# A change to a kernel

A Trainium2 kernel in raw Bass for eight cores. Each change is traced through the code before it is run; then its result is given, and at the end why.

## The inputs

From the reference program:

~~~python
kernel_name = 'mk_adaln_d1_jaxref_r8_7ec6e3'
~~~

The reference program's inputs, by name, type and shape, before any split over the cores:

~~~text
L0_attn_hidden_states: float32 [4, 1024, 256]
L0_attn_W_qkv: float32 [256, 8192]
L0_attn_W_z: float32 [256, 4096]
L0_attn_W_b: float32 [256, 32]
L0_attn_W_a: float32 [256, 32]
L0_attn_conv_w: float32 [8192, 4]
L0_attn_conv_b: float32 [8192]
L0_attn_dt_bias: float32 [32]
L0_attn_A_log: float32 [32]
L0_attn_norm_gamma: float32 [128]
L0_attn_W_out: float32 [4096, 256]
L0_ffn_w_gate_up: float32 [2048, 256]
L0_ffn_w_down: float32 [256, 1024]
L0_c: float32 [4, 256]
L0_wmod: float32 [256, 1536]
~~~

## The kernel

This version passes the check below. Parts that the changes do not touch are left out, as marked.

~~~python
from contextlib import ExitStack
from typing import NamedTuple
import numpy as np
import concourse.bass as bass
from concourse import mybir
F32 = mybir.dt.float32
BF16 = mybir.dt.bfloat16
ALU = mybir.AluOpType
ACT = mybir.ActivationFunctionType
CORES = 8
P = 128
BATCH, SEQ, D = 4, 1024, 256
KH, VH = 16, 32
C = 128
NC = 4
TOK = C * NC
HALVES = SEQ // TOK
NCC = HALVES * NC
KD = D // P
KEY_DIM = KH * P
# ... lines 21 to 24 left out
NU = 2 * NC
BL = 32
NBL = C // BL
SB = 16
NSB = C // SB
SOLVE_OPS = 2 * (SB - 1)
# ... lines 31 to 36 stand in the diff
VEC = (0, 1, 3, 4)
ITEMS = HALVES * KH
POOL_SETUP = 14
WC = KD * 2 * P + 2 * D
class Item(NamedTuple):
    n: int
    @property
    def full(self):
        return self.n % HALVES == 1
    @property
    def f(self):
        return self.n // HALVES
    @property
    def k(self):
        return self.n // HALVES
    @property
    def p(self):
        return self.n % 2
    @property
    def w(self):
        return self.f % 2
    @property
    def r(self):
        return self.n % RING
    @property
    def l(self):
        return self.n % 3
    @property
    def m(self):
        return self.n // 2
    @property
    def half(self):
        return self.n % HALVES
    @property
    def first(self):
        return 0 if self.full else 1
    def before(self, of_prefix, of_full):
        return of_prefix * (self.n - self.f) + of_full * self.f
    def part(self, i):
        return self.before(3, 4) + i - self.first + 1
    def tap(self, i, j):
        return self.before(9, 12) + 3 * (i - self.first) + j
def adaln_block(nc, x, has_prefix, w_qkv, w_ba_in, w_c, conv_in, dt_bias, a_log, gamma, w_gu, w_down, cond, w_mod, out):
    ctx = ExitStack()
    def sb(name, shape, dt=F32):
        return ctx.enter_context(nc.sbuf_tensor(name, shape, dt))
    def sem(name):
        return ctx.enter_context(nc.semaphore(name))
    def need(eng, sem, value):
        if value > 0:
            eng.wait_ge(sem, value)
    with ctx:
        mask_incl = sb("mask_incl", [P, P])
        mask_after = sb("mask_after", [P, P])
        ident = sb("ident", [P, P])
# ... lines 92 to 97 left out
        conv_par = sb("conv_par", [P, KH, 4, 5])
        w_ba = sb("w_ba", [P, KD, 2 * VH])
        dt_b = sb("dt_b", [P, VH])
        neg_exp_a = sb("neg_exp_a", [P, VH])
# ... lines 102 to 107 left out
        ht = [sb(f"ht{t}", [P, KD, TOK]) for t in range(HALVES)]
        stats = sb("stats", [P, NCC + NC, 6])
        mean_var = sb("mean_var", [P, NCC + NC, 2])
        rstd = sb("rstd", [P, NCC + NC])
        table = sb("table", [P, 5, NCC, VH])
        states = sb("states", [P, KH, 2 * P])
        tails = sb("tails", [P, KH, 4, TAIL])
# ... lines 115 to 121 left out
        pt = [sb(f"pt{r}", [P, NU, C]) for r in range(RING)]
        vs_all = sb("vs", [P, RING, NU, P])
        vs = [vs_all[:, r, :, :] for r in range(RING)]
        sca = [sb(f"sca{r}", [P, 8 * NC]) for r in range(RING)]
        lt = [sb(f"lt{l}", [P, NU, C]) for l in range(3)]
# ... lines 127 to 133 stand in the diff
        vt = sb("vt", [P, 2, TOK])
        ff_th = vt
        dec = sb("dec", [P, NU, C])
        kkm = sb("kkm", [P, NC, C])
        kqm = sb("kqm", [P, NC, C])
# ... lines 139 to 159 left out
        gt = sb("gt", [P, 2, P])
        got = sb("got", [P, 2, P])
        def flat(t):
            return t[:, :, :].rearrange("p a b -> p (a b)")
# ... lines 164 to 170 stand in the diff
        wgu_t = flat(cv_th).rearrange("p (k o) -> p k o", k=KD)
        wd_t = flat(raw)[:, 0:NI * D].rearrange("p (i d) -> p i d", i=NI)
        cond_rows = tmpq
        gate_sign = flat(lt[2])[:, 0:2 * D].rearrange("p (g d) -> p g d", g=2)
        au, th_b = (flat(lt[2])[:, 512 + i * NCC * VH:512 + (i + 1) * NCC * VH].rearrange("p (c h) -> p c h", c=NCC)
                    for i in range(2))
        a_abs, a_exp = (flat(kqm)[:, i * NCC * VH:(i + 1) * NCC * VH].rearrange("p (c h) -> p c h", c=NCC) for i in range(2))
# ... lines 178 to 183 stand in the diff
        X, Q, V, J = R = [ctx.enter_context(nc.psum_tensor(name, [P, 512], F32)) for name in ("x_", "q_", "v_", "j_")]
        names = """pool_setup in_small in_cond in_wmod in_x0 in_x1 in_x1_again in_ffn in_conv scratch_zero bank_zero
# ... lines 186 to 194 stand in the diff
        t16_ready q0_done q0_ready t32_done t32_ready
        mdiag t64_diag q1_done q1_ready m12_done t21_done m12_ready t21_ready q2_done q2_ready m2_done minv_ready
        s_masked ks_done qs_done r_ready tq_ready w_done ue_ready u_ready su_done pu_done s_upd o_ready
        z_done z_ready sg_ready og_ready sq_acc rr_eps rr_ready gt_ready gtr_done got_ready y_done"""
        S = {n: sem(n) for n in names.split()}
        wa_in, wc_in = [S["wa0"], S["wa1"]], [S["wc0"], S["wc1"]]
        def slots(slot):
            def item(n):
                return Item(n) if 0 <= n < ITEMS else None
            for t in range(ITEMS + 5):
                slot(*(item(t - stage) for stage in range(6)))
        def full(item):
            return item is not None and item.full
        def unit(h, c):
            return h * NC + c
        def scalar_of(a, which, c, h):
            return table[:, which, a.half * NC + c, 2 * a.k + h:2 * a.k + h + 1]
        block = ctx.enter_context(nc.Block())
        @block.sync
        def _(sp):
            sp.dma_start(xp, x[0]).then_inc(S["in_x0"], 16)
            sp.dma_start(cond_t[:, :], cond).then_inc(S["in_cond"], 16)
            sp.dma_start(w_mods, w_mod).then_inc(S["in_wmod"], 16)
            sp.dma_start(xt, x[1]).then_inc(S["in_x1"], 16)
            sp.dma_start(w_ba[:, :, :], w_ba_in).then_inc(S["in_small"], 16)
            with nc.allow_non_contiguous_dma(reason="small vectors, once"):
                sp.dma_start(gamma_c[:, :], gamma.rearrange("(p a) -> p a", a=1)).then_inc(S["in_small"], 16)
                sp.dma_start(prefix_flag[:, :], has_prefix).then_inc(S["in_small"], 16)
            sp.dma_start(dt_b[:, :], dt_bias.rearrange("(a h) -> a h", a=1).to_broadcast([P, VH])).then_inc(S["in_small"], 16)
            sp.dma_start(neg_exp_a[:, :], a_log.rearrange("(a h) -> a h", a=1).to_broadcast([P, VH])).then_inc(S["in_small"], 16)
            def load_wa(a):
                need(sp, S["proj_done"], (a.n - 1) * 4)
                sp.dma_start(wa[a.p][:, :, :], w_qkv[a.k]).then_inc(wa_in[a.p], 16)
            load_wa(Item(0))
            sp.dma_start(conv_par[:, :, :, :], conv_in).then_inc(S["in_conv"], 16)
            sp.wait_ge(S["pool_setup"], POOL_SETUP)
            sp.dma_start(t_scr, minv[0][0:NU * NBL, :, :].rearrange("p u i -> p (u i)")).then_inc(S["scratch_zero"], 16)
            sp.wait_ge(S["scratch_zero"], 16)
            def diagonal(b):
# ... lines 234 to 239 stand in the diff
                need(sp, S["lb_in"], n * 32)
                for b in range(NBL):
                    sp.dma_start(l_scr.rearrange("(u b) (j i) -> b j u i", b=NBL, i=BL)[b],
                                 lt[s.l][diagonal(b), :, diagonal(b)]).then_inc(S["lb_out"], 16)
                sp.wait_ge(S["lb_out"], (n + 1) * 16 * NBL)
                need(sp, S["solve_step"], (n - 1) * SOLVE_OPS)
                for half in range(2):
                    ps, hs = half_blocks(half)
                    sp.dma_start(blocks[s.p][ps, :].rearrange("u (j i) -> u j i", i=SB),
                                 l_scr.rearrange("u (j i) -> u j i", i=BL)[:, hs, hs]).then_inc(S["lb_in"], 16)
            def solved_back(v):
                n = v.n
                sp.wait_ge(S["solve_step"], (n + 1) * SOLVE_OPS)
                need(sp, S["t16_in"], n * 16)
                for half in range(2):
                    ps, hs = half_blocks(half)
                    sp.dma_start(t_scr.rearrange("u (c i) -> u c i", i=BL)[:, hs, hs],
                                 tinv[v.p][ps, :].rearrange("u (c i) -> u c i", i=SB)).then_inc(S["tb_out"], 16)
                sp.wait_ge(S["tb_out"], (n + 1) * 32)
                need(sp, S["t16_ready"], n)
                need(sp, S["t32_done"], n)
                sp.dma_start(t16t[:, :, :], t_scr.rearrange("(u b) (c i) -> (b c) u i", b=NBL, i=BL)).then_inc(S["t16_in"], 16)
            def load_wc(d):
                need(sp, S["y_done"], (d.f - 1) * NC)
                sp.dma_start(wc[d.w][:, :], w_c[d.k]).then_inc(wc_in[d.w], 16)
            def slot(a, s, v, d, c, o):
                if v is not None:
# ... lines 267 to 272 stand in the diff
                    blocks_out(a)
            slots(slot)
            sp.wait_ge(S["silu_done"], 7 * KH)
            sp.dma_start(wgu_t, w_gu).then_inc(S["in_ffn"], 16)
            sp.dma_start(wd_t, w_down).then_inc(S["in_ffn"], 16)
            sp.wait_ge(S["pu_done"], (KH - 1) * NC)
            sp.dma_start(xt, x[1]).then_inc(S["in_x1_again"], 16)
            sp.wait_ge(S["out_stored"], 16)
        @block.gpsimd
        def _(pool):
# ... lines 283 to 289 left out
            setup(pool.memset(ident[:, :], 0.0))
            setup(pool.memset(ones[:, :], 1.0), True)
            setup(pool.affine_select(out=ident[:, :], in_=ident[:, :], compare_op=ALU.not_equal, fill=1.0,
                                     base=0, pattern=[[-1, P]], channel_multiplier=1))
            for m in (mask_incl, mask_after):
                setup(pool.memset(m[:, :], 1.0))
            setup(pool.memset(eye_blocks[:, :], 0.0), True)
            setup(pool.affine_select(out=mask_incl[:, :], in_=mask_incl[:, :], compare_op=ALU.is_ge, fill=0.0,
                                     base=0, pattern=[[1, P]], channel_multiplier=-1))
            setup(pool.affine_select(out=mask_after[:, :], in_=mask_after[:, :], compare_op=ALU.is_gt, fill=0.0,
# ... lines 300 to 312 left out
            for t in range(HALVES):
                deviations(t, t * NC, (t + 1) * NC)
            pool.wait_ge(S["thb_ready"], 1)
            pool.tensor_scalar(table[:, BETA, :, :], th_b[:, :, :], 0.5, 0.5, ALU.mult, ALU.add).then_inc(S["beta_ready"], 1)
# ... lines 317 to 320 left out
            def head(a):
                pool.wait_ge(S["conv_tap"], a.before(9, 12))
                if a.full:
                    pool.wait_ge(S["tail_saved"], a.k + 1)
# ... lines 325 to 337 stand in the diff
                                   ALU.mult, ALU.mult).then_inc(S["tail_saved"], 1)
            def key_scalars(s):
                n, r = s.n, s.r
# ... lines 341 to 358 left out
                cs = slice(s.half * NC, (s.half + 1) * NC)
                for h in range(2):
                    pool.tensor_tensor(sca[r][:, NAA + h * NC:NAA + (h + 1) * NC], rk2[:, 2 * NC:3 * NC],
                                       table[:, BETA, cs, 2 * s.k + h], ALU.mult).then_inc(S["sc_ready"], 1)
                pool.wait_ge(S["sc_ready"], n * 2 + 2)
                for h in range(2):
                    pool.tensor_tensor(sca[r][:, NAR + h * NC:NAR + (h + 1) * NC], sca[r][:, NAA + h * NC:NAA + (h + 1) * NC],
                                       table[:, EXP_REST, cs, 2 * s.k + h], ALU.mult).then_inc(S["scal_k"], 1)
            def query_scalars(s):
# ... lines 368 to 378 left out
                cs = slice(s.half * NC, (s.half + 1) * NC)
                for h in range(2):
                    pool.tensor_tensor(sca[r][:, EGQ + h * NC:EGQ + (h + 1) * NC], sca[r][:, RQ:RQ + NC],
                                       table[:, EXP_G, cs, 2 * s.k + h], ALU.mult).then_inc(S["scq_ready"], 1)
# ... lines 383 to 411 left out
            def slot(a, s, v, d, c, o):
                if full(o):
                    step(o, 3)
                if a is not None:
                    head(a)
                if full(c):
# ... lines 418 to 424 stand in the diff
                    mask_state(c)
                if a is not None and not a.full:
                    save_tail(a)
# ... lines 428 to 438 left out
            deviations(HALVES, NCC, NCC + NC)
        @block.scalar
        def _(act):
# ... lines 442 to 444 left out
            act.activation(neg_exp_a[:, :], neg_exp_a[:, :], ACT.Exp).then_inc(S["a_decay"], 1)
            def modulate(t, dst, banks, v):
                act.wait_ge(S["mod_ready"], 3)
                for k in range(KD):
                    act.wait_ge(S["ht_psum"], t * KD + k + 1)
                    act.activation(dst[:, k, :], banks[k][:, :], ACT.Identity, bias=mod_t[:, v, k:k + 1],
                                   scale=mod_t[:, v + 1, k:k + 1]).then_inc(S["ht_ready"], 1)
            for t in range(HALVES):
                modulate(t, ht[t], R[2 * t:2 * t + 2], 0)
            ba = PB[0][:, :].rearrange("p (c h) -> p c h", c=NCC)
            act.wait_ge(S["ba_done"], 1)
            act.wait_ge(S["au_ready"], 1)
            act.activation(th_b[:, :, :], ba[:, :, 0:VH], ACT.Tanh, scale=0.5).then_inc(S["thb_ready"], 1)
            act.activation(a_abs, au[:, :, :], ACT.Abs).then_inc(S["abs_ready"], 1)
            act.wait_ge(S["abs_ready"], 1)
            act.activation(a_exp, a_abs, ACT.Exp, scale=-1.0).then_inc(S["aexp_ready"], 1)
# ... lines 461 to 463 left out
            act.wait_ge(S["cum_done"], 1)
            act.activation(table[:, EXP_G:EXP_ALL, :, :].rearrange("p e c h -> p (e c h)"), PB[1][:, :], ACT.Exp
                           ).then_inc(S["exp_ready"], 1)
            act.activation(table[:, EXP_ALL, :, :].rearrange("p c h -> p (c h)"), R[2][:, 0:NCC * VH], ACT.Exp
                           ).then_inc(S["exp_ready"], 1)
            act.wait_ge(S["in_conv"], 16)
            def evacuate(a, i):
                act.wait_ge(S["proj_done"], a.n * 4 + i + 1)
                if a.n > 0:
                    front = Item(a.n - 1)
                    act.wait_ge(S["silu_done"], front.part(max(i, front.first)))
                    if i == 0:
                        act.wait_ge(S["tail_saved"], a.n - a.f)
                if i < a.first:
                    act.activation(raw[:, i, TOK:TOK + TAIL], PB[i % 2][:, 0:TAIL], ACT.Copy).then_inc(S["raw_in"], 1)
                    return
# ... lines 480 to 491 stand in the diff
                act.wait_ge(S["conv_tap"], a.tap(i, 3))
                act.activation(th[:, i, :], cv[:, i, :], ACT.Tanh, scale=0.5).then_inc(S["th_ready"], 1)
            def k_rows(s):
# ... lines 495 to 497 left out
                act.activation(ktok[s.r][:, :, :], PB[1][:, :].rearrange("p (c i) -> p c i", c=NC), ACT.Copy
# ... lines 499 to 505 left out
            def k_products(s):
                act.wait_ge(S["kk_done"], s.n + 1)
                need(act, S["lt_ready"], s.n * NU)
                act.activation(kkm[:, :, :], PB[0][:, :].rearrange("p (c i) -> p c i", c=NC), ACT.Copy
                               ).then_inc(S["kkm_ready"], 1)
            def q_sums(s):
                act.wait_ge(S["qt_done"], s.f + 1)
                need(act, S["scal_q"], s.f * 3)
                for c in range(NC):
                    act.activation(squares[:, :, :], PB[0][:, c * P:(c + 1) * P].rearrange("p (a b) -> p a b", a=NC), ACT.Square,
                                   accum_out=sums[:, c:c + 1]).then_inc(S["ssq_ready"], 1)
                    act.wait_ge(S["ssq_ready"], s.f * NC + c + 1)
            def v_rows(s, h):
# ... lines 519 to 522 left out
                for c in range(NC):
                    act.activation(vs[r][:, unit(h, c), :], PB[h][:, c * P:(c + 1) * P], ACT.Copy,
                                   scale=sca[r][:, NK + c:NK + c + 1]).then_inc(S["vs_ready"], 1)
            def blocks_of(bank, rows=slice(0, P)):
                return bank[rows, 0:NU * BL].rearrange("p (u i) -> p u i", u=NU)
            def joined32(d):
                act.wait_ge(S["t32_done"], d.n + 1)
                need(act, S["q1_done"], d.n)
                act.activation(t32[:, :, :], blocks_of(J), ACT.Copy).then_inc(S["t32_ready"], 1)
# ... lines 532 to 537 left out
            def coupling32(d):
                act.wait_ge(S["q1_done"], d.n + 1)
                need(act, S["t21_done"], d.n)
                act.activation(q1s[:, :, :], blocks_of(J), ACT.Copy).then_inc(S["q1_ready"], 1)
# ... lines 542 to 547 left out
            def lower64(d):
                act.wait_ge(S["t21_done"], d.n + 1)
                act.activation(t64[BL:64, :, 0:BL], blocks_of(J, slice(BL, 64)), ACT.Copy).then_inc(S["t21_ready"], 1)
# ... lines 551 to 571 left out
            def new_values(c, j):
# ... lines 573 to 576 left out
                for h in range(2):
                    e = NAR + h * NC + j
                    act.activation(us_end[:, h, :], X[:, (2 + h) * P:(3 + h) * P], ACT.Copy, scale=sca[c.r][:, e:e + 1]
                                   ).then_inc(S["ue_ready"], 1)
                if c.full:
                    need(act, S["pu_done"], c.f * NC + j)
                    for h in range(2):
                        e = NAA + h * NC + j
                        act.activation(us[:, h, :], X[:, (2 + h) * P:(3 + h) * P], ACT.Copy, scale=sca[c.r][:, e:e + 1]
# ... lines 586 to 593 left out
            def flush(c, j):
                act.wait_ge(S["gtr_done"], c.f * NC + j + 1)
                need(act, S["y_done"], c.f * NC + j)
                act.activation(got[:, :, :], V[:, 0:2 * P].rearrange("p (h i) -> p h i", h=2), ACT.Copy,
                               scale=gamma_c[:, 0:1]).then_inc(S["got_ready"], 1)
            def slot(a, s, v, d, c, o):
# ... lines 600 to 622 left out
                    decayed_q(c, 3)
                if a is not None:
                    tanh(a, 1)
                if d is not None:
# ... lines 627 to 638 stand in the diff
                    flush(o, 3)
                if full(c):
                    flush(c, 0)
                    square_sums(c, 2)
# ... lines 643 to 673 left out
            modulate(HALVES, ht[1], R[0:2], 2)
            for i in range(NI):
                bank = PB[0] if i % 2 == 0 else R[2]
# ... lines 677 to 682 left out
        def _(dve):
            def layernorm(src, dst, t):
# ... lines 685 to 691 left out
                for c in range(NC):
                    e = t * NC + c
                    dve.tensor_scalar(dst[:, c, :], src[:, c, :], mean_var[:, e, 0:1], rstd[:, e:e + 1], ALU.subtract, ALU.mult
# ... lines 695 to 706 left out
            for t, (name, src) in enumerate((("in_x0", xp), ("in_x1", xt))):
                dve.wait_ge(S[name], 16)
                layernorm(src, hn[t], t)
# ... lines 710 to 717 left out
            ba = PB[0][:, :].rearrange("p (c h) -> p c h", c=NCC)
            dve.wait_ge(S["ba_done"], 1)
            dve.tensor_tensor(au[:, :, :], ba[:, :, VH:2 * VH], dt_b[:, :].unsqueeze(1).to_broadcast([P, NCC, VH]), ALU.add
                              ).then_inc(S["au_ready"], 1)
            dve.wait_ge(S["aln_ready"], 1)
            dve.wait_ge(S["au_ready"], 1)
            dve.scalar_tensor_tensor(out=au[:, :, :], in0=au[:, :, :], scalar=0.0, in1=a_ln,
                                     op0=ALU.max, op1=ALU.add).then_inc(S["g_mul"], 1)
            dve.wait_ge(S["g_mul"], 1)
# ... lines 727 to 732 stand in the diff
            dve.wait_ge(S["gate_step"], 1)
            dve.tensor_scalar(gate_sign[:, :, :], gate_sign[:, :, :], -1.0, None, ALU.add).then_inc(S["gate_step"], 1)
            dve.wait_ge(S["gate_step"], 2)
            dve.tensor_tensor(gate_b[:, :, :], rows, gate_sign[:, :, :], ALU.mult).then_inc(S["gate_step"], 1)
# ... lines 737 to 739 left out
            dve.tensor_reduce(out=ident_bl[:, :], in_=ident[:, :].rearrange("p (b c) -> p c b", c=BL), op=ALU.add,
                              axis=mybir.AxisListType.X).then_inc(S["eye_ready"], 1)
            dve.wait_ge(S["eye_ready"], 1)
            dve.tensor_copy(q0s[:, :, :], ident_bl[:, :].unsqueeze(1).to_broadcast([P, NU, BL])).then_inc(S["eye_ready"], 1)
            dve.tensor_reduce(out=second_half[:, :], in_=ident_bl[:, SB:BL], op=ALU.add, axis=mybir.AxisListType.X
# ... lines 745 to 748 left out
            def taps(a, lo, hi):
                for step in range(max(lo, 3 * a.first), hi):
                    i, j = step // TAIL, step % TAIL + 1
                    if j == 1:
                        dve.wait_ge(S["raw_in"], a.n * 4 + i + 1)
                        dve.wait_ge(S["conv_start"], a.part(i))
                        dve.wait_ge(S["head_ready"], a.n + 1)
                    else:
                        dve.wait_ge(S["conv_tap"], a.tap(i, j - 1))
                    dve.scalar_tensor_tensor(out=cv[:, i, :], in0=raw[:, i, TAIL - j:TAIL - j + TOK],
                                             scalar=conv_par[:, a.k, i, j:j + 1], in1=cv[:, i, :], op0=ALU.mult, op1=ALU.add
                                             ).then_inc(S["conv_tap"], 1)
            def silu(s, i):
# ... lines 762 to 771 left out
                dve.wait_ge(S["th_ready"], s.part(i))
                dve.scalar_tensor_tensor(out=dst, in0=th[:, i, :], scalar=1.0, in1=cv[:, i, :],
                                         op0=ALU.add, op1=ALU.mult).then_inc(S["silu_done"], 1)
            def mask_kq(s):
                dve.wait_ge(S["kq_done"], s.f + 1)
                dve.tensor_tensor(kqm[:, :, :], PB[1][:, :].rearrange("p (c i) -> p c i", c=NC),
                                  mask_incl[:, :].unsqueeze(1).to_broadcast([P, NC, C]), ALU.mult).then_inc(S["kqm_ready"], 1)
            def systems(s, h):
# ... lines 780 to 786 stand in the diff
                    u, e = unit(h, c), NAA + h * NC + c
                    dve.scalar_tensor_tensor(out=lt[s.l][:, u, :], in0=kkm[:, c, :], scalar=sca[s.r][:, e:e + 1],
                                             in1=dec[:, u, :], op0=ALU.mult, op1=ALU.mult).then_inc(S["lt_ready"], 1)
            def products(s, h):
# ... lines 791 to 793 left out
                dve.tensor_tensor(pt[s.r][:, us_, :], kqm[:, :, :], dec[:, us_, :], ALU.mult).then_inc(S["pt_ready"], 1)
            def solve(v, lo, hi):
# ... lines 796 to 802 left out
                for e in range(lo, hi):
                    j = e // 2
                    rows, cols = SB - 1 - j, j + 1
                    need(dve, S["solve_step"], base + e)
                    prod = solve_tmp[:, 0:rows * cols].rearrange("p (c i) -> p c i", i=rows)
                    if e % 2 == 0:
                        coef = block[:, j * SB + j + 1:(j + 1) * SB].unsqueeze(1).to_broadcast([NU * NSB, cols, rows])
                        row = inv[:, 0:cols, j:j + 1].to_broadcast([NU * NSB, cols, rows])
                        dve.tensor_tensor(prod, coef, row, ALU.mult).then_inc(S["solve_step"], 1)
                    else:
                        rest = inv[:, 0:cols, j + 1:SB]
# ... lines 814 to 819 left out
            def couplings16(d):
                dve.wait_ge(S["q0_done"], d.n + 1)
                dve.scalar_tensor_tensor(out=q0s[:, :, 0:SB], in0=J[:, 0:NU * SB].rearrange("p (u i) -> p u i", u=NU),
                                         scalar=second_half[:, 0:1],
                                         in1=ident_bl[:, 0:SB].unsqueeze(1).to_broadcast([P, NU, SB]), op0=ALU.mult, op1=ALU.add
                                         ).then_inc(S["q0_ready"], 1)
            def turned32(d):
                dve.wait_ge(S["t32_ready"], d.n + 1)
                need(dve, S["w_done"], (d.n - 1) * NC)
                for b in range(NBL):
                    blk = slice(b * BL, (b + 1) * BL)
                    dve.transpose(minv[d.p][blk, :, blk], J[blk, 0:NU * BL].rearrange("p (u i) -> p u i", u=NU)
                                  ).then_inc(S["mdiag"], 1)
            def right_side(c, j, h):
# ... lines 834 to 837 left out
                dve.scalar_tensor_tensor(out=rn[:, h, :], in0=X[:, h * P:(h + 1) * P],
                                         scalar=scalar_of(c, EXP_G, j, h), in1=vs[c.r][:, unit(h, j), :],
                                         op0=ALU.mult, op1=ALU.subtract).then_inc(S["r_ready"], 1)
# ... lines 841 to 970 left out
            def gated_add(dst, src, banks, gate, half_sem, done_sem):
                for i in range(2):
                    dve.tensor_tensor(y_tmp[:, 2 * i:2 * i + 2, :], banks[i][:, :].rearrange("p (c d) -> p c d", c=2),
                                      gate_b[:, gate, :].unsqueeze(1).to_broadcast([P, 2, D]), ALU.mult).then_inc(half_sem, 1)
# ... lines 975 to 977 left out
            dve.wait_ge(S["y_done"], KH * NC)
# ... lines 979 to 983 left out
            for i in range(NI):
                gate, up = (PB[0], PB[1]) if i % 2 == 0 else (R[2], R[3])
# ... lines 986 to 996 left out
        def _(pe):
            mm = pe.matmul
            def to_channels(t, src, banks):
                pe.wait_ge(S["hn_ready"], t * NC + NC)
                for k in range(KD):
                    for c in range(NC):
                        last = pe.transpose(banks[k][:, c * P:(c + 1) * P], src[:, c, k * P:(k + 1) * P], ident[:, :])
                    last.then_inc(S["ht_psum"], 1)
# ... lines 1005 to 1007 left out
            for i, v in enumerate(VEC):
                for hh in range(KD):
                    o = i * KD + hh
                    for k in range(KD):
                        last = mm(Y[0][:, o:o + 1], w_mods[:, k, v * D + hh * P:v * D + (hh + 1) * P], cond_silu[:, k:k + 1],
                                  start=(k == 0), stop=(k == KD - 1))
            last.then_inc(S["mod_done"], 1)
            to_channels(0, hn[0], R[0:2])
            pe.wait_ge(S["rows_ready"], KD)
            for i, v in enumerate((2, 5)):
                for k in range(KD):
                    last = mm(Y[1][:, i * D:(i + 1) * D], cond_rows[:, k, :], w_mods[:, k, v * D:(v + 1) * D],
                              start=(k == 0), stop=(k == KD - 1))
            last.then_inc(S["gates_done"], 1)
            to_channels(1, hn[1], R[2:4])
            pe.wait_ge(S["in_small"], 16 * 5)
            for t in range(HALVES):
                pe.wait_ge(S["ht_ready"], (t + 1) * KD)
                for c in range(NC):
                    o = (t * NC + c) * 2 * VH
                    for k in range(KD):
                        last = mm(PB[0][:, o:o + 2 * VH], ht[t][:, k, c * C:(c + 1) * C], w_ba[:, k, :],
                                  start=(k == 0), stop=(k == KD - 1))
            last.then_inc(S["ba_done"], 1)
            pe.wait_ge(S["g_ready"], 1)
            g_all = table[:, G_, :, :].rearrange("p c h -> p (c h)")
            for i, (m, o) in enumerate(((mask_incl, PB[1][:, 0:NCC * VH]), (mask_after, PB[1][:, NCC * VH:2 * NCC * VH]),
# ... lines 1035 to 1040 stand in the diff
            for y in Y:
                for g in range(2):
                    last = mm(y[:, g * D:(g + 1) * D], zeros[:, 0:P], zeros, start=True, stop=True, skip_group_check=True)
            last.then_inc(S["y_zero"], 1)
            pe.wait_ge(S["thb_ready"], 1)
            pe.wait_ge(S["exp_ready"], 2)
            def project(a, i, k):
                tokens = slice(0, TOK) if i >= a.first else slice(TOK - TAIL, TOK)
                if k == 0:
                    if i == 0:
                        pe.wait_ge(wa_in[a.p], (a.m + 1) * 16)
                    if i < 2:
                        need(pe, S["vs_ready"], a.n * NU)
                    elif i - 2 < a.first:
                        pe.wait_ge(S["raw_in"], a.n * 4 + i - 1)
                    else:
                        pe.wait_ge(S["conv_start"], a.part(i - 2))
                last = mm(PB[i % 2][:, 0:tokens.stop - tokens.start], wa[a.p][:, k, i * P:(i + 1) * P], ht[a.half][:, k, tokens],
# ... lines 1059 to 1072 stand in the diff
                last.then_inc(S["kt_done"], 1)
# ... lines 1074 to 1080 stand in the diff
                    pe.wait_ge(S["silu_done"], s.part(1))
                for c in range(NC):
                    cs = slice(c * C, (c + 1) * C)
                    last = mm(PB[i][:, cs], kt[s.r][:, cs], rhs[:, cs], start=True, stop=True)
                last.then_inc(done, 1)
            def q_rows(s):
                pe.wait_ge(S["kkm_ready"], s.n + 1)
                pe.wait_ge(S["silu_done"], s.part(1))
                for c in range(NC):
                    last = pe.transpose(PB[0][:, c * P:(c + 1) * P], qt[s.r][:, c * C:(c + 1) * C], ident[:, :])
                last.then_inc(S["qt_done"], 1)
            def v_rows(s, h):
# ... lines 1093 to 1102 left out
                pe.wait_ge(S["silu_done"], s.part(2 + h))
                for c in range(NC):
                    last = pe.transpose(PB[h][:, c * P:(c + 1) * P], vt[:, h, c * C:(c + 1) * C], ident[:, :])
                last.then_inc(S["v_tr"], 1)
            def z_rows(c, i):
# ... lines 1108 to 1114 left out
                for j in (2 * i, 2 * i + 1):
                    for k in range(KD):
                        last = mm(V[:, j % 2 * 2 * P:(j % 2 + 1) * 2 * P], ht[1][:, k, j * C:(j + 1) * C], wz[c.w][:, k, :],
                                  start=(k == 0), stop=(k == KD - 1))
                last.then_inc(S["z_done"], 1)
            def to_value_channels(c, j):
# ... lines 1121 to 1125 left out
                for h in range(2):
                    last = pe.transpose(V[:, h * P:(h + 1) * P], gt[:, h, :], ident[:, :])
# ... lines 1128 to 1189 left out
            def states_in(c, j):
# ... lines 1191 to 1197 left out
                mm(X[:, 0:2 * P], kt[c.r][:, cs], states[:, c.k, :], start=True, stop=True).then_inc(S["ks_done"], 1)
                if c.full:
                    need(pe, S["o_ready"], c.f * NC + j)
                    mm(Q[:, 0:2 * P], qt[c.r][:, cs], states[:, c.k, :], start=True, stop=True).then_inc(S["qs_done"], 1)
            def w_rows(c, j):
                n = c.n
                pe.wait_ge(S["r_ready"], n * NU + 2 * j + 2)
                for h in range(2):
                    last = mm(X[:, (2 + h) * P:(3 + h) * P], minv[c.p][:, unit(h, j), :], rn[:, h, :], start=True, stop=True)
                last.then_inc(S["w_done"], 1)
            def chunk_out(c, j):
# ... lines 1209 to 1212 left out
                mm(X[:, 0:2 * P], ktok[c.r][:, j, :], us_end[:, :, :].rearrange("p h i -> p (h i)"), start=True, stop=True
                   ).then_inc(S["su_done"], 1)
                if c.full:
                    pe.wait_ge(S["pt_ready"], c.f * 2 + 2)
                    pe.wait_ge(S["tq_ready"], c.f * NU + 2 * j + 2)
                    for h in range(2):
                        last = mm(Q[:, (2 + h) * P:(3 + h) * P], pt[c.r][:, unit(h, j), :], us[:, h, :], start=True, stop=True)
# ... lines 1220 to 1224 left out
            def slot(a, s, v, d, c, o):
# ... lines 1226 to 1247 left out
                if a is not None:
                    parts(a, 3)
                if d is not None:
# ... lines 1251 to 1264 stand in the diff
                    states_in(d, 0)
                if a is not None:
                    gram(a, 0)
# ... lines 1268 to 1305 left out
            to_channels(HALVES, hn[0], R[0:2])
            pe.wait_ge(S["ht_ready"], (HALVES + 1) * KD)
            pe.wait_ge(S["in_ffn"], 32)
            for i in range(NI):
                pair = (PB[0], PB[1]) if i % 2 == 0 else (R[2], R[3])
                need(pe, S["ff_ready"], i - 1)
                for bank, o, done in ((pair[0], i, S["gate_done"]), (pair[1], NI + i, S["up_done"])):
                    for k in range(KD):
                        last = mm(bank[:, :], wgu_t[:, k, o * P:(o + 1) * P], ht[1][:, k, :], start=(k == 0), stop=(k == KD - 1))
# ... lines 1315 to 1322 left out
def build_program():
    nc = bass.Bass("TRN2", target_bir_lowering=False)
    def given(name, shape):
        return nc.dram_tensor(name, shape, F32, kind="ExternalInput").ap()
# ... lines 1327 to 1351 left out
def kernel(L0_attn_hidden_states, L0_attn_W_qkv, L0_attn_W_z, L0_attn_W_b, L0_attn_W_a, L0_attn_conv_w,
# ... lines 1353 to 1377 left out
    for core in range(CORES):
        b, half = divmod(core, HALVES)
# ... lines 1380 to 1389 left out
    for core in range(CORES):
        b, half = divmod(core, HALVES)
        out[b, half * TOK:(half + 1) * TOK] = res.results[core]["out"].transpose(1, 0, 2).reshape(TOK, D)
    return out
~~~

## The check

Each version is built for the chip and then run in the instruction-level simulator with its race detector on. The run must end, and the outputs must be finite and agree with the reference within bounds. A version can fail by a data race, a semaphore race, a deadlock, NaN or inf, wrong values, a read of memory that it has not written, or a refusal by the build. The simulator fills memory that was never written with NaN and refuses most reads of bytes that still belong to an earlier tile. The race detector takes semaphore waits and drains, with what follows from them, as order. Queue order serves between TensorE's matmuls and transposes, except in the row-tile case below; on another engine it does not order a compute instruction's write after an earlier compute instruction's read, whatever the distance. It also counts as data races, when nothing orders them, two engines on one PSUM bank and 32-partition quadrant, reads included; two matmuls from different row tiles of one tiling mode into one bank and quadrant; and two Pool instructions in which different Q7 cores both read or both write the same 16 partitions, the cores being counted from each operand's start partition. A wait on an engine's compute instruction covers its earlier compute instructions. Most reads of SBUF or PSUM bytes last written under another tensor's name are refused, padding included.

## Change 1, to the kernel above

~~~diff
--- before.py
+++ after.py
@@ -31,6 +31,7 @@
 EPS_NORM = 1e-6
 EPS_LN = 1e-5
 GATE_MIN = 0.25
+LOG_MIN = -1e30
 BETA, G_, EXP_G, EXP_REST, EXP_ALL = range(5)
 RQ, NK, NAA, EGQ, NAR = 0, NC, 2 * NC, 4 * NC, 6 * NC
 RING = 4
@@ -127,7 +128,8 @@
         blocks = [sb(f"blocks{p}", [NU * NSB, SB * SB]) for p in range(2)]
         tinv = [sb(f"tinv{p}", [NU * NSB, SB * SB]) for p in range(2)]
         minv = [sb(f"minv{p}", [P, NU, C]) for p in range(2)]
-        gm = sb("gm", [P, NU, C])
+        gm = [sb(f"gm{p}", [P, NU, C]) for p in range(2)]
+        g_rows = sb("g_rows", [P, HALVES, C])
         raw = sb("raw", [P, 4, TAIL + TOK])
         cv_th = sb("cv_th", [P, 8, TOK])
         cv, th = cv_th[:, 0:4, :], cv_th[:, 4:8, :]
@@ -164,7 +166,7 @@
         xp, xt = (flat(b).rearrange("p (c d) -> p c d", c=NC) for b in pt[0:2])
         ff_g = flat(pt[2]).rearrange("p (a t) -> p a t", a=2)
         w_mods = vs_all[:, 0:3, :, :].rearrange("p r u i -> p (r u i)").rearrange("p (k n) -> p k n", k=KD)
-        hn = [flat(b).rearrange("p (c d) -> p c d", c=NC) for b in (gm, lt[1])]
+        hn = [flat(b).rearrange("p (c d) -> p c d", c=NC) for b in (gm[0], lt[1])]
         x1 = flat(dec).rearrange("p (c d) -> p c d", c=NC)
         y_tmp = flat(pt[3]).rearrange("p (c d) -> p c d", c=NC)
         ff = vs_all[:, :, :, :].rearrange("p r u i -> p (r u i)").rearrange("p (i t) -> p i t", i=NI)
@@ -178,6 +180,7 @@
         a_ln = flat(kkm)[:, 0:NCC * VH].rearrange("p (c h) -> p c h", c=NCC)
         zeros = flat(us_end)
         l_scr = nc.dram_tensor("l_scratch", [NU * NBL, BL * BL], F32, kind="Internal").ap()
+        g_scr = nc.dram_tensor("g_scratch", [HALVES * KH, NU * C], F32, kind="Internal").ap()
         t_scr = nc.dram_tensor("t_scratch", [NU * NBL, BL * BL], F32, kind="Internal").ap()
         Y = [ctx.enter_context(nc.psum_tensor(f"y{i}", [P, 512], F32)) for i in range(2)]
         PB = [ctx.enter_context(nc.psum_tensor(f"pb{i}", [P, 512], F32)) for i in range(2)]
@@ -186,9 +189,10 @@
         cond_tanh a_decay neg_a silu_half cond_ready rows_ready mod_done gates_done mod_ready gate_step eye_ready y_zero
         ln_stats ln_eps ln_rstd hn_ready ht_psum ht_ready ba_done au_ready thb_ready abs_ready aexp_ready
         aln_ready g_ready g_mul cum_done exp_ready beta_ready
+        cum_rows rows_copied cum_cols cum_ready rows_out rows_in gm_sub
         x1_half x1_ready gate_done up_done th_ff ff_half ff_ready down_done down_half out_ready out_stored
         wa0 wa1 wc0 wc1
-        head_ready gm_ready proj_done raw_in conv_start conv_tap tail_saved d_done d_ready
+        head_ready gm_ready proj_done raw_in conv_start conv_tap tail_saved d_ready
         th_ready silu_done kk_done kq_done kkm_ready kqm_ready qt_done ssq_ready ssk_ready
         scal_k scal_q sc_ready scq_ready kt_done ktok_ready v_tr vs_ready lt_ready pt_ready
         lb_out lb_in tb_init solve_step tb_out t16_in
@@ -234,6 +238,19 @@
                 return slice(b * BL, (b + 1) * BL)
             def half_blocks(half):
                 return slice(half * NU * NBL, (half + 1) * NU * NBL), slice(half * SB, (half + 1) * SB)
+            for t in range(HALVES):
+                sp.wait_ge(S["rows_copied"], 1)
+                for c in range(NC):
+                    sp.dma_start(g_scr[t * KH:(t + 1) * KH, :].rearrange("k (h c i) -> c (k h) i", h=2, c=NC)[c],
+                                 g_rows[c * VH:(c + 1) * VH, t, :]).then_inc(S["rows_out"], 16)
+            sp.wait_ge(S["rows_out"], HALVES * NC * 16)
+            sp.wait_ge(S["ht_psum"], HALVES * KD)
+            def load_rows(a):
+                need(sp, S["d_ready"], a.n - 1)
+                row = a.half * KH + a.k
+                sp.dma_start(gm[a.p][:, :, :].rearrange("p u i -> p (u i)"),
+                             g_scr[row:row + 1, :].to_broadcast([P, NU * C])).then_inc(S["rows_in"], 16)
+            load_rows(Item(0))
             def blocks_out(s):
                 n = s.n
                 sp.wait_ge(S["lt_ready"], n * NU + NU)
@@ -267,6 +284,7 @@
                     solved_back(v)
                 if a is not None and a.n + 1 < ITEMS:
                     load_wa(Item(a.n + 1))
+                    load_rows(Item(a.n + 1))
                 if full(s):
                     load_wc(s)
                 if a is not None:
@@ -325,13 +343,16 @@
                     pool.tensor_copy(raw[:, :, 0:TAIL], tails[:, a.k, :, :]).then_inc(S["head_ready"], 1)
                 else:
                     pool.memset(raw[:, :, 0:TAIL], 0.0).then_inc(S["head_ready"], 1)
-            def masked_g(a):
-                need(pool, S["ht_psum"], 2 * KD)
-                need(pool, S["d_done"], a.n * 2)
-                for h in range(2):
-                    for c in range(NC):
-                        pool.tensor_scalar(gm[:, unit(h, c), :], mask_incl[:, :], scalar_of(a, G_, c, h), 1.0,
-                                           ALU.mult, ALU.mult).then_inc(S["gm_ready"], 1)
+            def log_decays(a):
+                rows = gm[a.p][:, :, :].rearrange("p (h c) i -> p h c i", h=2)
+                cols = table[:, G_, a.half * NC:(a.half + 1) * NC, 2 * a.k:2 * a.k + 2].rearrange("p c h -> p h c")
+                pool.wait_ge(S["rows_in"], a.n * 16 + 16)
+                pool.wait_ge(S["cum_ready"], 1)
+                pool.tensor_tensor(rows, rows, cols.unsqueeze(3).to_broadcast([P, 2, NC, C]), ALU.subtract
+                                   ).then_inc(S["gm_sub"], 1)
+                pool.wait_ge(S["gm_sub"], a.n + 1)
+                pool.tensor_scalar(gm[a.p][:, :, :], gm[a.p][:, :, :], 0.0, LOG_MIN, ALU.min, ALU.max
+                                   ).then_inc(S["gm_ready"], 1)
             def save_tail(a):
                 pool.wait_ge(S["raw_in"], a.n * 4 + 4)
                 pool.tensor_scalar(tails[:, a.k, :, :], raw[:, :, TOK:TOK + TAIL], prefix_flag[:, 0:1], 1.0,
@@ -418,7 +439,7 @@
                     step(c, 0)
                     gates(c, 1)
                 if a is not None:
-                    masked_g(a)
+                    log_decays(a)
                 if s is not None:
                     start_solver(s)
                 if c is not None and not c.full:
@@ -480,12 +501,11 @@
                 act.activation(raw[:, i, TAIL:TAIL + TOK], PB[i % 2][:, :], ACT.Copy).then_inc(S["raw_in"], 1)
                 act.activation(cv[:, i, :], PB[i % 2][:, :], ACT.Identity, bias=conv_par[:, a.k, i, 4:5],
                                scale=conv_par[:, a.k, i, 0:1]).then_inc(S["conv_start"], 1)
-            def decay(a, h):
-                act.wait_ge(S["d_done"], a.n * 2 + h + 1)
+            def decay(a):
+                act.wait_ge(S["gm_ready"], a.n + 1)
                 need(act, S["lt_ready"], a.n * NU)
                 need(act, S["pt_ready"], a.f * 2)
-                act.activation(dec[:, h * NC:(h + 1) * NC, :], PB[h][:, :].rearrange("p (c i) -> p c i", c=NC), ACT.Exp
-                               ).then_inc(S["d_ready"], 1)
+                act.activation(dec[:, :, :], gm[a.p][:, :, :], ACT.Exp).then_inc(S["d_ready"], 1)
             def tanh(a, i):
                 if i < a.first:
                     return
@@ -627,12 +647,11 @@
                     couplings64(d)
                 if a is not None:
                     evacuate(a, 3)
-                    decay(a, 0)
                 if d is not None:
                     joined128(d)
                 if a is not None:
                     tanh(a, 2)
-                    decay(a, 1)
+                    decay(a)
                 if full(d):
                     decayed_q(d, 0)
                 if full(o):
@@ -727,6 +746,11 @@
             dve.wait_ge(S["neg_a"], 1)
             dve.tensor_tensor(table[:, G_, :, :], au[:, :, :], neg_exp_a[:, :].unsqueeze(1).to_broadcast([P, NCC, VH]),
                               ALU.mult).then_inc(S["g_ready"], 1)
+            dve.wait_ge(S["cum_rows"], 1)
+            dve.tensor_copy(g_rows[:, :, :].rearrange("p t i -> p (t i)"), V[:, 2 * P:4 * P]).then_inc(S["rows_copied"], 1)
+            dve.wait_ge(S["cum_done"], 1)
+            dve.wait_ge(S["cum_cols"], 1)
+            dve.tensor_copy(table[:, G_, :, :].rearrange("p c h -> p (c h)"), J[:, 0:NCC * VH]).then_inc(S["cum_ready"], 1)
             dve.wait_ge(S["gates_done"], 1)
             rows = Y[1][:, :].rearrange("p (g d) -> p g d", g=2)
             dve.tensor_scalar(gate_sign[:, :, :], rows, 0.0, 2.0, ALU.is_ge, ALU.mult).then_inc(S["gate_step"], 1)
@@ -780,7 +804,7 @@
                 n = s.n
                 if h == 0:
                     need(dve, S["q2_done"], n - 2)
-                    dve.wait_ge(S["d_ready"], n * 2 + 2)
+                    dve.wait_ge(S["d_ready"], n + 1)
                     dve.wait_ge(S["sc_ready"], n * 2 + 2)
                     dve.wait_ge(S["kkm_ready"], n + 1)
                 for c in range(NC):
@@ -1035,6 +1059,14 @@
                                         (ones, R[2][:, 0:NCC * VH]))):
                 last = mm(o, m[:, :], g_all, start=True, stop=True)
             last.then_inc(S["cum_done"], 1)
+            for t in range(HALVES):
+                last = mm(V[:, (2 + t) * P:(3 + t) * P], table[:, G_, t * NC:(t + 1) * NC, :].rearrange("p c h -> p (c h)"),
+                          mask_incl[:, :], start=True, stop=True)
+            last.then_inc(S["cum_rows"], 1)
+            pe.wait_ge(S["rows_copied"], 1)
+            for t in range(HALVES):
+                last = pe.transpose(J[:, t * P:(t + 1) * P], g_rows[:, t, :], ident[:, :])
+            last.then_inc(S["cum_cols"], 1)
             pe.wait_ge(S["gate_step"], 3)
             pe.wait_ge(S["mod_ready"], 1)
             pe.wait_ge(S["bank_zero"], 1)
@@ -1059,14 +1091,9 @@
                           start=(k == 0), stop=(k == KD - 1))
                 if k == KD - 1:
                     last.then_inc(S["proj_done"], 1)
-            def decay(a, h):
-                pe.wait_ge(S["gm_ready"], a.n * NU + NU)
-                pe.wait_ge(S["conv_start"], a.part(2 + h))
-                mm(PB[h][:, :], mask_after[:, :], gm[:, h * NC:(h + 1) * NC, :].rearrange("p c i -> p (c i)"),
-                   start=True, stop=True).then_inc(S["d_done"], 1)
             def k_rows(s):
                 n = s.n
-                pe.wait_ge(S["d_ready"], n * 2 + 2)
+                pe.wait_ge(S["conv_start"], s.part(3))
                 pe.wait_ge(S["silu_done"], s.part(1) if not s.full else s.part(0))
                 for c in range(NC):
                     last = pe.transpose(PB[1][:, c * P:(c + 1) * P], kt[s.r][:, c * C:(c + 1) * C], ident[:, :])
@@ -1074,7 +1101,7 @@
             def gram(s, i):
                 rhs, done = ((kt[s.r], S["kk_done"]), (qt[s.r], S["kq_done"]))[i]
                 if i == 0:
-                    pe.wait_ge(S["d_ready"], s.n * 2 + 1)
+                    pe.wait_ge(S["conv_start"], s.part(2))
                     pe.wait_ge(S["silu_done"], s.part(1) if not s.full else s.part(0))
                 else:
                     pe.wait_ge(S["ktok_ready"], s.n + 1)
@@ -1251,14 +1278,10 @@
                     join64(d)
                 if c is not None:
                     chunk_out(c, 3)
-                if a is not None:
-                    decay(a, 0)
                 if d is not None:
                     make128(d)
                 if full(o):
                     project_out(o, 2)
-                if a is not None:
-                    decay(a, 1)
                 if full(c):
                     to_value_channels(c, 0)
                 if d is not None:
~~~

### Trace

1. The diff, hunk by hunk:
 - `LOG_MIN = -1e30` is added.
 - `gm` becomes two tiles, and `g_rows` [P, 2, 128] is new. Growth is 4096 + 1024 bytes per partition.
 - `hn[0]` now aliases `gm[0]`.
 - DRAM scratch `g_scr` [32, 1024] is new.
 - New semaphores are cum_rows, rows_copied, cum_cols, cum_ready, rows_out, rows_in and gm_sub. `d_done` is gone.
 - SP gains eight stores from `g_rows` to `g_scr`, and `load_rows` per item.
 - Pool: `masked_g` is replaced by `log_decays`.
 - ACT: two `decay` calls on PB become one on `gm`.
 - DVE gains two PSUM copies, one from V[:, 256:512] and one from J[:, 0:256].
 - `systems` waits `d_ready` n + 1.
 - PE gains two matmuls into V[:, 256:512] and two transposes into J[:, 0:256]. Its `decay` is removed, and `k_rows` and `gram` get new waits.

2. Space. Growth is 5120 bytes per partition. The allocation lines are partly left out, so the total cannot be formed. No printed line shows an overflow.

3. Are the values the same? V[(c h), i] = sum over tok of g[tok]·mask_incl[tok, i]. `mask_incl` keeps i − p ≥ 0, so this is the inclusive sum G_i. The transpose gives G_j on partition j, in columns t·128 + c·32 + head, which is the order of `p c h -> p (c h)`. `rows - cols` is G_i − G_j. For i < j it is not negative, since g is not positive, and `ALU.min` with 0.0 makes it 0, so exp gives 1. For i ≥ j it is the decay sum. The removed matmul, with a strict "after" mask, gave the same sums and 0 elsewhere. The values agree up to rounding.

4. Layout of `g_scr`. `"k (h c i) -> c (k h) i"` has k stride 1024 and h stride 512. Since 1024 = 2·512, the pair merges into 32 rows of step 512. The source for c = 0 is `g_rows[0:32, t, :]` and for c = 3 is partitions 96:128. Both are 32 × 128. Item 0 (half 0, k 0) reads row 0, and item 31 (half 1, k 15) reads row 31. The stores count 2·4·16 = 128, and SP waits `HALVES * NC * 16` = 128 before the first load, so the DRAM read follows the writes.

5. Does `gm[0]` still hold `hn[0]` when row 0 lands? SP waits `ht_psum` ≥ 4, which the two `to_channels` calls produce (2 each) after reading both `hn` tiles. That is ordered. At the end, the last reader of `gm[0]` is `decay` of item 30. DVE has waited `d_ready` ≥ 32 in `systems` of item 31 before the last layernorm. Closed.

6. Reuse of `gm[a.p]`. `load_rows` of item n waits `d_ready` ≥ n − 1, which means item n − 2 has been exponentiated. Item 2 waits 1 and item 31 waits 30. `d_ready` follows `gm_ready`, so Pool's accesses are covered as well. On Pool, the subtract increments `gm_sub` and the clamp waits a.n + 1. Closed.

7. PB after the removed `decay`. `gram(s, 0)` writes PB[0] after `conv_start` part(2), whose ACT read of PB[0] is the last. `k_rows` writes PB[1] after part(3). The old `d_ready` waits guarded a PB read that no longer exists. These close.

8. Can the new set-up block deadlock? PE increments `cum_rows`, DVE copies and raises `rows_copied`, PE transposes and raises `cum_cols`, and DVE copies J. Each wait is on an earlier stage, and SP's wait on `rows_copied` comes after all the set-up inputs have been issued. No cycle appears.

9. Overwriting `table[:, G_]`. DVE waits `cum_done` and `cum_cols` ≥ 1. The latter is on PE after both new matmuls that read the table. Pool waits `cum_ready`. Ordered.

10. Which banks do the new PE writes touch? `X, Q, V, J = R`, so V is R[2]. The existing third sum goes to `R[2][:, 0:NCC * VH]`, which is V[:, 0:256]. The new matmuls go to `V[:, (2 + t) * P:(3 + t) * P]`, columns 256:384 and 384:512 of that same 2 KiB bank, on all 128 partitions. Is anyone reading the bank then? ACT runs `act.wait_ge(S["cum_done"], 1)`, first an Exp of PB[1], then an Exp of `R[2][:, 0:NCC * VH]`, which brings `exp_ready` to 2.

11. What orders that ACT read against the PE writes? `cum_done` is incremented by the last sum, after which PE goes straight to the new matmuls with no wait between. PE's `pe.wait_ge(S["exp_ready"], 2)` stands only after `y_zero`, many instructions later. ACT's read waits for `cum_done` alone, not `cum_rows`. Neither precedes the other. The columns are disjoint, but the Trainium skill's PSUM page counts bank and quadrant, so a TensorE write against a ScalarE read at other columns still collides. This stays open as a fault.

12. The DVE copy of `V[:, 2 * P:4 * P]` waits `cum_rows` only, so it too is unordered with ACT's Exp of V[:, 0:256]. The same page counts two readers of one bank as a collision. This is a second instance.

13. `rows_in`. `load_rows(Item(1))` is issued in slot 0 with `need` of 0, so it may be in flight beside item 0's load on one semaphore. Pool's wait for 16 can be met by a mix of the two DMAs' partial increments. The skill's DMA page asks for one semaphore per in-flight slot. This is a later fault: it needs `rows_out` complete, which comes after the V writes.

14. Weighing. The V bank conflict is met during set-up, with no ordering on any schedule. The shared `rows_in` semaphore comes after it. The forecast is a data race reported on bank V between ACT's Exp and PE's cumulative-row matmuls, or DVE's copy.

Verdict before the run: it fails with a data race (chance of passing: 4 in 100).

### Result

The version failed with a data race.

~~~text
PsumBankConflict: PSUM bank conflict (core 0): Activation READ(v_) and the earlier PE WRITE(v_) both use PSUM bank 6, partitions 0-31, and nothing orders them: the earlier instruction is PE instruction #57 and engine Activation is only synchronized with PE instructions through #55.
Prior Instruction I-12833 :  PE Matmult out=[dt.float32@v__set+384:[[512, 128], [1, 128]]] in=[dt.float32@mask_incl_set:[[128, 128], [1, 128]], dt.float32@table_set+384:[[1280, 128], [1, 128]]] start_tensor_calc=True stop_tensor_calc=True tile_size=(128, 128) tile_position=(0, 0)  update:S[cum_rows]++1
Current Instruction I-2778 : ACT Activation out=[dt.float32@table_set+1024:[[1280, 128], [1, 256]]] in=[dt.float32@v__set:[[512, 128], [1, 256]], 0, 1, 0] func=ActivationFunctionType.Exp  update:S[exp_ready]++1
~~~

## Trying a fix

Steps 10 to 12 found it: PE #57 (`cum_rows`) and the Activation `Exp` share `v_`, bank 6, while Activation knows PE only through #55. PE must wait for `exp_ready` 2 first, which orders DVE's copy too. Step 13's shared `rows_in` is split by parity.

~~~diff
--- before.py
+++ after.py
@@ -190,5 +190,5 @@
         ln_stats ln_eps ln_rstd hn_ready ht_psum ht_ready ba_done au_ready thb_ready abs_ready aexp_ready
         aln_ready g_ready g_mul cum_done exp_ready beta_ready
-        cum_rows rows_copied cum_cols cum_ready rows_out rows_in gm_sub
+        cum_rows rows_copied cum_cols cum_ready rows_out rows_in0 rows_in1 gm_sub
         x1_half x1_ready gate_done up_done th_ff ff_half ff_ready down_done down_half out_ready out_stored
         wa0 wa1 wc0 wc1
@@ -250,5 +250,5 @@
                 row = a.half * KH + a.k
                 sp.dma_start(gm[a.p][:, :, :].rearrange("p u i -> p (u i)"),
-                             g_scr[row:row + 1, :].to_broadcast([P, NU * C])).then_inc(S["rows_in"], 16)
+                             g_scr[row:row + 1, :].to_broadcast([P, NU * C])).then_inc(S[f"rows_in{a.p}"], 16)
             load_rows(Item(0))
             def blocks_out(s):
@@ -347,5 +347,5 @@
                 rows = gm[a.p][:, :, :].rearrange("p (h c) i -> p h c i", h=2)
                 cols = table[:, G_, a.half * NC:(a.half + 1) * NC, 2 * a.k:2 * a.k + 2].rearrange("p c h -> p h c")
-                pool.wait_ge(S["rows_in"], a.n * 16 + 16)
+                pool.wait_ge(S[f"rows_in{a.p}"], (a.m + 1) * 16)
                 pool.wait_ge(S["cum_ready"], 1)
                 pool.tensor_tensor(rows, rows, cols.unsqueeze(3).to_broadcast([P, 2, NC, C]), ALU.subtract
@@ -1060,4 +1060,5 @@
                 last = mm(o, m[:, :], g_all, start=True, stop=True)
             last.then_inc(S["cum_done"], 1)
+            pe.wait_ge(S["exp_ready"], 2)
             for t in range(HALVES):
                 last = mm(V[:, (2 + t) * P:(3 + t) * P], table[:, G_, t * NC:(t + 1) * NC, :].rearrange("p c h -> p (c h)"),
~~~

Both `Exp` reads need only `cum_done`, so the PE wait cannot close a cycle. DVE's V copy follows `cum_rows` and thus the reads. Each parity semaphore has one load in flight, since load n waits for `d_ready` n − 1, after Pool's wait for item n − 2. The remaining risk is an order that the removed `d_done` and `d_ready` waits gave to left-out lines. A pass is somewhat more likely than not. Chance of passing: 66 in 100.

The patched version passed the check.

The run confirms the PE wait and the parity split together; the patched version was not run on a chip. The PE wait cures the bank conflict by real order. Sending the row sums to `J[:, 2 * P:4 * P]` would be another place, not run. No run tested the shared `rows_in` with the PE wait in place. By the code it was a fault: the increments of item 1's load are ordered neither after Pool's wait for 16 nor after the increments of item 0's load, so they can fill that count before item 0's rows have all landed.

## Why change 1 failed

The deciding rule, on the Trainium skill's PSUM page, goes by bank and quadrant, so disjoint columns do not help. In the passing kernel, the next PE writes into V after the third sum came after PE's later wait for `exp_ready`.

A chip can be harmed: the same page says nothing arbitrates, and overlapping accesses raise `PSUM_COLLISION` and give a colliding read wrong data. Whether the Exp of `PB[1]` first would keep them apart in time was not run.

The trace in hindsight. The forecast before the first run was right, by the right cause. Steps 10 and 11 decided it. Step 12's second instance, DVE's copy of V beside ACT's Exp, went unreported; in the patched version that copy follows `cum_rows`, and so the Exp. Step 13's shared `rows_in` was not reached by the failing run; the patched version uses `rows_in0` and `rows_in1` with `(a.m + 1) * 16`, and each parity's next load waits `d_ready`. Step 2 left the space total open; the patch changes no tile, and the patched version builds. Step 3 rested partly on a left-out line for `mask_after`.

To carry over. When a change puts new TensorE output into the free columns of a PSUM bank, list every access by another engine, read or write, to any column of that bank in the same 32-partition quadrants, and find the wait that orders each one before or after the new write.
